# A change to a kernel

A Trainium2 kernel in raw Bass. Each change is traced through the code before it is run; then its result is given, and at the end why.

## The inputs

The reference program's inputs, by name, type and shape:

~~~text
x: float32 [12500, 16]
src: int32 [400000]
dst: int32 [400000]
edge_attr_8: float32 [400000, 8]
L1_gnn_node_enc_w0: float32 [16, 64]
L1_gnn_node_enc_b0: float32 [64]
L1_gnn_node_enc_w1: float32 [64, 64]
L1_gnn_node_enc_b1: float32 [64]
L1_gnn_node_enc_g: float32 [64]
L1_gnn_node_enc_beta: float32 [64]
L1_gnn_edge_enc_w0: float32 [8, 64]
L1_gnn_edge_enc_b0: float32 [64]
L1_gnn_edge_enc_w1: float32 [64, 64]
L1_gnn_edge_enc_b1: float32 [64]
L1_gnn_edge_enc_g: float32 [64]
L1_gnn_edge_enc_beta: float32 [64]
L1_gnn_edge_blk_w0: float32 [2, 192, 64]
L1_gnn_edge_blk_b0: float32 [2, 64]
L1_gnn_edge_blk_w1: float32 [2, 64, 64]
L1_gnn_edge_blk_b1: float32 [2, 64]
L1_gnn_edge_blk_g: float32 [2, 64]
L1_gnn_edge_blk_beta: float32 [2, 64]
L1_gnn_node_blk_w0: float32 [2, 128, 64]
L1_gnn_node_blk_b0: float32 [2, 64]
L1_gnn_node_blk_w1: float32 [2, 64, 64]
L1_gnn_node_blk_b1: float32 [2, 64]
L1_gnn_node_blk_g: float32 [2, 64]
L1_gnn_node_blk_beta: float32 [2, 64]
L1_gnn_dec_w0: float32 [64, 64]
L1_gnn_dec_b0: float32 [64]
L1_gnn_dec_w1: float32 [64, 16]
L1_gnn_dec_b1: float32 [16]
~~~

## The kernel

This version passes the check below. Parts that the changes do not touch are left out, as marked.

~~~python
from contextlib import ExitStack, contextmanager
from functools import partial
import concourse.bass as bass
from concourse import mybir
ALU = mybir.AluOpType
ACT = mybir.ActivationFunctionType
# ... lines 7 to 12 stand in the diff
N_NODES, N_EDGES, X_DIM, E_DIM, D, OUT_DIM, STEPS = 12500, 400000, 16, 8, 64, 16, 2
TILES = 4
CHUNK = TILES * P
ROUND = 2 * CHUNK
WIN = 64
# ... lines 18 to 20 left out
NODES = 2 * NT * NODE_TILE
HI = NODES // P
N_TABLE = P * -(-(N_NODES + 1) // P)
# ... lines 24 to 27 left out
XROW = 64
XG = 32
# ... lines 30 to 33 left out
QUAD = 4
FAST_ROUNDS = QUAD * -(-N_EDGES // (QUAD * ROUND))
FAST_BLOCKS = -(-FAST_ROUNDS * ROUND // BLOCK_E)
WINDOWS = -(-N_NODES // WIN)
SLOT_CHUNKS = -(-N_EDGES // CHUNK) + WINDOWS
MAX_BLOCKS = -(-SLOT_CHUNKS * CHUNK // BLOCK_E)
SLOTS = MAX_BLOCKS * BLOCK_E
MAX_ROUNDS = SLOTS // ROUND
# ... lines 42 to 44 left out
READY_LESS = 2 * READY_STEP * READY_ROUND - (UPPER + NODE_TILE)
# ... lines 46 to 53 stand in the diff
NHI = N_TABLE // P
VEC = ["edge_enc", "edge_blk0", "edge_blk1", "node_enc", "node_blk0", "node_blk1"]
EDGE_MLPS = ["edge_enc", "edge_blk0", "edge_blk1"]
# ... lines 57 to 59 left out
NVEC = DEC_B0 + 1
# ... lines 61 to 63 left out
    def sem(name):
        made.append(nc.alloc_semaphore(name=tag + name))
        return made[-1]
# ... lines 67 to 72 left out
    def back(self, k):
        q = self.b - k
        return Slot(self.m + q // QUAD, q % QUAD)
    def exists(self):
        return not isinstance(self.m, int) or self.m >= 0
# ... lines 78 to 83 left out
def wait(eng, sem, slot, per=1):
    if slot.exists():
        eng.wait_ge(sem, slot.n * per + per)
def landed(eng, sems, slot, per=16):
    if slot.exists():
        eng.wait_ge(sems[slot.b], slot.m * per + per)
def held(eng, passed):
    eng.sem_inc(passed, 1)
def every_round(pool, body, count_sb, first=0):
    for n in range(first, FAST_ROUNDS - 1):
        body(n)
    sort = pool.value_load(count_sb[0:1, 0:1], min_val=0, max_val=1)
# ... lines 96 to 107 stand in the diff
    quads = load_count(eng, count_sb, "quads")
    early = quads - 1 - (NT - 1) * LATE // QUAD
    for m in range(first):
# ... lines 111 to 131 left out
def gnn_kernel(nc, x, src, dst, edge_attr, w, out):
    with ExitStack() as ctx:
        def sb(name, shape, dt=F32):
            return ctx.enter_context(nc.sbuf_tensor(name, shape, dt))
        def dram(name, shape, dt=F32):
            return nc.dram_tensor(name, shape, dt, kind="Internal").ap()
        src_d = dram("src_slots", (SLOTS,), I32)
        dst_d = dram("dst_slots", (SLOTS,), I32)
# ... lines 140 to 145 stand in the diff
        ps_d = [dram(f"sender_part{s}", (LAST_BASE + WIN, D)) for s in range(STEPS)]
        pr_d = [dram(f"receiver_part{s}", (LAST_BASE + WIN, D)) for s in range(STEPS)]
        node_d = [dram(f"node_state{s}", (NT, P, NODE_TILE)) for s in range(STEPS)]
        x2_d = dram("node_x", (NT, P, 2 * TILES * X_DIM))
        edge_d = dram("edge_state", (MAX_ROUNDS, P, CHUNK))
        part_f = sb("part_f", [P, 1])
        part64 = sb("part64", [P, 1])
        row_f = sb("row_f", [P, P])
        row_bf = sb("row_bf", [P, P], BF16)
        ident = sb("ident", [P, P])
        mean_w = sb("mean_w", [P, P])
        eps_c = sb("eps_c", [P, 1])
        vecs = sb("vecs", [P, NVEC])
        vmean = sb("vmean", [P, NVEC])
        dec_b1 = sb("dec_b1", [P, OUT_DIM])
        enc_w0 = sb("enc_w0", [P, TILES, P])
        nenc_w0 = sb("nenc_w0", [32, P])
        w1 = {k: sb("w1_" + k, [P, P]) for k in VEC}
# ... lines 164 to 167 left out
        b1_parts = sb("b1_parts", [96, len(VEC), 8, D], BF16)
        one_bf = sb("one_bf", [96, P], BF16)
        sum_g = sb("sum_g", [XROW + XG, 1])
# ... lines 171 to 173 left out
        agg = sb("agg", [P, NODES])
        buf = dict(
            part=sb("n_part", [XROW + XG, 2, NODE_TILE]), was=sb("n_was", [P, NODE_TILE]), h=sb("n_h", [P, NODE_TILE]),
            sq=sb("n_sq", [P, 8, D]), t=sb("n_t", [P, TILES, 2, D]), new=sb("n_new", [P, NODE_TILE]), hd=sb("n_hd", [P, NODE_TILE]),
            stage=[sb(f"n_stage{q}", [P, TILES, 2, D]) for q in range(2)], xin=sb("n_xin", [P, 2, TILES, X_DIM]),
            x2=sb("n_x2", [P, 2, TILES, X_DIM]), xh=sb("n_xh", [P, 2, TILES, X_DIM]), xs=sb("n_xs", [P, 2, TILES, X_DIM]),
            hn=sb("n_hn", [P, TILES, 2, X_DIM]), ht=sb("n_ht", [32, NODE_TILE]), res=sb("n_res", [P, 2, TILES, OUT_DIM]),
            **{k: sb("n_" + k, [P, 8]) for k in ("din", "mean", "var", "dev", "red", "sd", "rs")})
        base_sb = sb("base_sb", [1, 2 * MAX_ROUNDS], I32)
        count_sb = sb("count_sb", [1, 6], I32)
        deg = sb("deg", [P, P])
        aw_raw = [sb(f"aw_raw{s}", [D, D]) for s in range(STEPS)]
        late = ctx.enter_context(semaphores(nc, "late_"))
        s_ld, s_at, take_ok = late("weights_landed"), late("attr_copied"), late("taken")
        g_in = [late(f"g_in{b}") for b in range(QUAD)]
# ... lines 189 to 233 left out
        with ExitStack() as c1:
# ... lines 235 to 242 left out
            hx = c1.enter_context(nc.sbuf_tensor("hx", [P, P, X_DIM], F32))
# ... lines 244 to 268 left out
            with nc.Block() as block:
# ... lines 270 to 324 left out
                    def step(ins):
                        k[0] += 1
                        ins.then_inc(s_c, 1)
                        dve.wait_ge(s_c, k[0])
# ... lines 329 to 373 left out
                def _(pe):
                    pe.wait_ge(s_far, 1)
                    nc.tensor.matmul(far_ps[0:1, 0:P], far[:, 0:1], ident[:, :], start=True, stop=True).then_inc(s_far_row, 1)
        sort_by_window(nc, src, dst, edge_attr, src_d, dst_d, attr_d, base_d, count_sb, row_f, part_f, ident)
# ... lines 378 to 391 stand in the diff
        ring.close()
        for s in range(STEPS):
            work = dict(nodes, mlp=f"node_blk{s}", w_in=nw0[s], w_mid=w1[f"node_blk{s}"], b1=parts_of(f"node_blk{s}"), w_agg=agg_w[s],
# ... lines 395 to 401 left out
def sort_by_window(nc, src, dst, edge_attr, src_d, dst_d, attr_d, base_d, count_sb, row_f, part_f, ident):
    with ExitStack() as ctx:
        def sb(name, shape, dt=F32):
            return ctx.enter_context(nc.sbuf_tensor("so_" + name, shape, dt))
        def ps(name):
            return ctx.enter_context(nc.psum_tensor("so_ps_" + name, [P, 512], F32))
        sem = ctx.enter_context(semaphores(nc, "so_"))
# ... lines 409 to 415 left out
        before = sb("before", [P, P])
# ... lines 417 to 435 left out
        with nc.Block() as block:
# ... lines 437 to 523 left out
            def _(dve):
                v = nc.vector
                sort = dve.value_load(count_sb[0:1, 0:1], min_val=0, max_val=1)
                with dve.If(sort > 0):
                    k = [0]
                    def step(ins):
                        k[0] += 1
                        ins.then_inc(dstep, 1)
                        dve.wait_ge(dstep, k[0])
# ... lines 533 to 561 left out
                    def place(t, first):
# ... lines 563 to 574 left out
                        v.tensor_reduce(pos_f[:, :], picked[:, :], AX_X, ALU.add).then_inc(pos_step, 1)
                        dve.wait_ge(pos_step, t * 2 + 2)
                        v.tensor_copy(pos[:, :], pos_f[:, :]).then_inc(pos_ok, 1)
                        v.tensor_tensor(cursor[:, :], cursor[:, :], more_ps[0:1, 0:W], ALU.add).then_inc(curs_ok, 1)
# ... lines 579 to 585 stand in the diff
            return ctx.enter_context(nc.sbuf_tensor("el_" + name, shape, dt))
        sem = ctx.enter_context(semaphores(nc, "el_"))
# ... lines 588 to 591 left out
        srow = sb("srow", [P, P], I32)
        drow = sb("drow", [P, P], I32)
        srow_f = sb("srow_f", [P, P])
        local_f = sb("local_f", [P, P])
# ... lines 596 to 611 stand in the diff
        zeros = sb("zeros", [P, P], BF16)
        zero_col = sb("zero_col", [P, 1])
        t_ps = ctx.enter_context(nc.psum_tensor("el_tps", [P, 512], F32))
# ... lines 615 to 617 left out
        base_in, base_made, base_turned, base_ok, rows_in, rows_f, digits, digits_ok, tr_done, lists_ok, lists_out, lo_ok, hi_ok, lo_done, hi_done, zero_ok, deg_ok = (
# ... lines 619 to 624 stand in the diff
        bc_in = [sem(f"bc_in{i}") for i in range(3)]
        half_cols = [slice(P // 2 * k, P // 2 * k + P // 2) for k in range(2)]
        per_block = BLOCK_E // ROUND
        def later(k):
            return not (isinstance(k, int) and k == 0)
        with nc.Block() as block:
# ... lines 631 to 640 left out
            def _(sp):
# ... lines 642 to 653 left out
                def store(k):
                    at = bass.ds(k, 1)
                    sp.wait_ge(lists_ok, k + 1)
# ... lines 657 to 662 stand in the diff
                                 high_c[:, k, :]).then_inc(digits_out, 16)
                def spread(r):
                    if r >= 3:
                        sp.wait_ge(hot_ok, r - 2)
# ... lines 667 to 681 left out
                for k, q in enumerate(half_cols):
                    sp.wait_ge(rows_ok, k + 1)
# ... lines 684 to 690 stand in the diff
            def _(act):
                def body(k):
# ... lines 693 to 701 stand in the diff
                    act.wait_ge(tr_done, k + 1)
                    nc.scalar.activation(idx_all[:, bass.ds(k * P, P)], t_ps[:, 0:P], ACT.Copy)
                    nc.scalar.activation(loc_all[:, bass.ds(k * P, P)], t_ps[:, P:2 * P], ACT.Copy).then_inc(lists_ok, 1)
# ... lines 705 to 723 left out
                nc.scalar.activation(agg[:, :], zero_col[:, 0:1].broadcast_to([P, NODES]), ACT.Copy).then_inc(agg_zero, 1)
# ... lines 725 to 730 stand in the diff
                v.memset(zeros[:, :], 0.0).then_inc(zero_ok, 1)
                v.memset(deg[:, :], 0.0).then_inc(zero_ok, 1)
                v.memset(zero_col[:, :], 0.0).then_inc(zero_ok, 1)
                dve.wait_ge(zero_ok, 3)
                dve.wait_ge(base_in, 32)
                v.tensor_scalar(base_f[:, :, :], base_row[:, :].rearrange("p (c t) -> p c t", t=1).broadcast_to([MAX_BLOCKS, C_BLOCK, TILES]),
                                float(LAST_BASE), -1.0, ALU.min, ALU.mult).then_inc(base_made, 1)
# ... lines 738 to 746 left out
                def high_digits(k, g, odd):
# ... lines 748 to 754 left out
# ... lines 755 to 760 stand in the diff
                        dve.wait_ge(tr_done, k)
                    v.tensor_copy(srow_f[:, :], srow[:, :]).then_inc(srow_ok, 1)
                    dve.wait_ge(digits, k + 1)
# ... lines 764 to 773 left out
                blocks = load_count(dve, count_sb, "blocks")
                for k in range(LIST_BLOCKS):
                    body(k, k % 2)
                with dve.Fori(0, (blocks - LIST_BLOCKS) // 2) as p:
# ... lines 778 to 783 stand in the diff
# ... lines 784 to 791 left out
                def step(ins):
                    k[0] += 1
                    ins.then_inc(part_step, 1)
                    dve.wait_ge(part_step, k[0])
# ... lines 796 to 802 left out
                def hot(r):
                    dve.wait_ge(bc_in[r % 3], r // 3 * 16 + 16)
                    if r >= 2:
                        dve.wait_ge(z_ok, r - 1)
                    v.tensor_scalar(hi_hot[r % 2][0:NHI, :], hi_bc[r % 3][0:NHI, :], part_f[0:NHI, 0:1], None,
                                    ALU.is_equal).then_inc(hot_ok, 1)
                def pick(r):
# ... lines 810 to 839 stand in the diff
                dve.wait_ge(scaled, LIST_BLOCKS)
            @block.tensor
            def _(pe):
# ... lines 843 to 878 left out
                def look(r):
# ... lines 880 to 886 stand in the diff
                    ins.then_inc(z_ok, 1)
# ... lines 888 to 890 left out
def norm_rows(nc, dve_step, act_step, h, t_in, sq, red, rinv, eps_c, n, var_ok=None):
# ... lines 892 to 897 left out
    ins = v.tensor_reduce(red, sq, AX_X, ALU.add)
# ... lines 899 to 908 left out
def wait_u(eng, sem, u, per=1):
    eng.wait_ge(sem, u * per + per)
class NodeTiles:
    def __init__(self, nc, sem, n_ps, more_ps, buf, agg, vecs, ident, eps_c, one_bf, mlp, w_in, w_mid, b1, w_agg=None, proj=None, tables=None,
                 x=None, x2_d=None, was_d=None, new_d=None, dec=None):
        self.nc, self.n_ps, self.buf, self.agg, self.vecs, self.ident, self.eps_c, self.one_bf = (
            nc, n_ps, buf, agg, vecs, ident, eps_c, one_bf)
        self.mlp, self.w_in, self.w_mid, self.b1, self.w_agg, self.proj, self.tables = mlp, w_in, w_mid, b1, w_agg, proj, tables
        self.x, self.x2_d, self.was_d, self.new_d, self.dec = x, x2_d, was_d, new_d, dec
        self.first, self.o_ps = w_agg is None, (n_ps, more_ps)
# ... lines 919 to 1006 left out
        self.nc.tensor.matmul(self.n_ps[:, :], self.w_in[:, :], b["was"][:, :], start=True, stop=False)
# ... lines 1008 to 1031 left out
            ins = self.nc.tensor.matmul(self.n_ps[:, P * i:P * i + P], self.buf["new"][r, P * i:P * i + P], self.proj[r, :],
                                        start=True, stop=True)
# ... lines 1034 to 1036 left out
        self.nc.tensor.matmul(self.n_ps[:, :], self.dec[0][:, :], self.buf["new"][:, :], start=True, stop=True).then_inc(self.hpre, 1)
# ... lines 1038 to 1043 left out
                ins = self.nc.tensor.matmul(self.o_ps[q][:, k:k + OUT_DIM], self.buf["hd"][r, P * i:P * i + P], self.dec[1][r, :],
                                            start=True, stop=True)
# ... lines 1046 to 1055 left out
        def step(ins):
            n[0] += 1
            ins.then_inc(self.dstep, 1)
            dve.wait_ge(self.dstep, u * per + n[0])
# ... lines 1060 to 1105 left out
        ins = v.tensor_scalar(b["new"][:, :], self.n_ps[:, :], self.col("g"), self.col("beta"), ALU.mult, ALU.add)
# ... lines 1107 to 1111 left out
        v.tensor_tensor(b["new"][:, :], b["new"][:, :], b["was"][:, :], ALU.add).then_inc(self.new_ok, 1)
    def dve_copy(self, dve, u, q):
        dve.wait_ge(self.o_ok, u * 2 + (q + 1))
        self.nc.vector.tensor_copy(self.buf["stage"][q][:, :, :, :].rearrange("p i t d -> p (i t d)"),
                                   self.n_ps[:, :]).then_inc(self.last_copied if q else self.copied, 1)
# ... lines 1117 to 1232 left out
    def dve_whole(self, dve, u, j):
# ... lines 1234 to 1242 left out
            self.dve_result(dve, u)
# ... lines 1244 to 1250 stand in the diff
        def many(k, name, shape, dt=F32):
            return [sb(f"{name}{i}", shape, dt) for i in range(k)]
        def ps(name):
            return ctx.enter_context(nc.psum_tensor("fl_" + name, [P, 512], F32))
        sem = ctx.enter_context(semaphores(nc, "fl_"))
        attr = many(QUAD, "attr", [P, 8, E_DIM])
        gx = many(QUAD, "gx", [P, TILES, 2, D + XG])
        t = many(QUAD, "t", [P, TILES, 2, D])
        ohb = many(QUAD, "ohb", [P, 8, WIN])
        e = many(QUAD, "e", [P, CHUNK])
        attr_t = many(2, "attr_t", [P, P])
        h = many(2, "h", [P, CHUNK])
# ... lines 1263 to 1282 stand in the diff
        col = lambda what: vecs[:, vcol("edge_enc", what):vcol("edge_enc", what) + 1]
        with nc.Block() as block:
            @block.sync
            def _(sp):
                def store(n):
                    if n.exists():
                        wait(sp, e_ok, n)
                        sp.dma_start(edge_d[bass.ds(n.n, 1)].rearrange("a p c -> (a p) c"), e[n.b][:, :]).then_inc(e_out[n.b], 16)
# ... lines 1291 to 1296 stand in the diff
                last = rounds_and_nodes(sp, body, count_sb, 2)
# ... lines 1298 to 1310 left out
            def _(pe):
# ... lines 1312 to 1322 left out
                def encode(n):
# ... lines 1324 to 1327 left out
                    for i in range(TILES):
                        ins = nc.tensor.matmul(h_ps[:, P * i:P * i + P], enc_w0[:, i, :], attr_t[n.half][:, :],
# ... lines 1330 to 1335 stand in the diff
                                        ident[:, :]).then_inc(turned_in, 1)
                def sums(n):
                    if not n.exists():
                        return
# ... lines 1340 to 1351 stand in the diff
                    wait(pe, e_ok, n.back(1))
                    for i in range(TILES):
                        ins = nc.tensor.transpose(t_ps[:, P * i:P * i + P], t[n.b][:, i, :, :].rearrange("p c d -> p (c d)"),
# ... lines 1355 to 1365 stand in the diff
                        rest_of_weights(n)
# ... lines 1367 to 1383 left out
                nc.tensor.matmul(y_ps[1][:, 0:D], ones_d[:, :], diag[k][:, :], start=True, stop=True).then_inc(s_rows, 1)
                pe.wait_ge(prepared, 1)
                last = rounds_and_nodes(pe, body, count_sb, 2)
# ... lines 1387 to 1407 stand in the diff
                    if not n.exists():
                        return
                    warm(ACT.Silu)
                    wait(act, pre, n)
                    wait(act, y_ok, n.back(2))
                    nc.scalar.activation(h[n.half][:, :], h_ps[:, :], ACT.Silu, bias=col("b0")).then_inc(h_ok, 1)
                    if i is not None:
# ... lines 1415 to 1433 stand in the diff
                nodes.act_end(act, done)
                held(act, passed)
            @block.vector
            def _(dve):
# ... lines 1438 to 1442 left out
                def one_hots(n):
                    if not n.exists():
                        return
# ... lines 1446 to 1456 stand in the diff
                    for to in (t[n.b][:, :, :, :], gx[n.b][:, :, :, 0:D]):
                        ins = v.tensor_tensor(to.rearrange("p i c d -> p (i c) d"), y_ps[n.half][:, :].rearrange("p (k d) -> p k d", d=D),
                                              rs[:, :].rearrange("p (k d) -> p k d", d=1).broadcast_to([P, 8, D]), ALU.mult)
                    ins.then_inc(t_ok, 1)
# ... lines 1461 to 1471 stand in the diff
                    at = [dve.value_load(base_sb[0:1, bass.ds(n.n * 2 + c, 1)], min_val=0, max_val=LAST_BASE) for c in range(2)]
# ... lines 1473 to 1480 left out
                def finish(n):
                    if not n.exists():
                        return
                    wait(dve, turned, n)
# ... lines 1485 to 1496 stand in the diff
                        rest_of_weights(n)
                k = [0]
                def step(ins):
                    k[0] += 1
                    ins.then_inc(s_c, 1)
                    dve.wait_ge(s_c, k[0])
# ... lines 1503 to 1552 left out
                for b in range(QUAD):
# ... lines 1554 to 1559 stand in the diff
                dve.wait_ge(s_ld, weights_landed)
                centre(["edge_enc"])
# ... lines 1562 to 1569 left out
                bias_parts("edge_enc", y_ps[1][:, 0:D])
                dve.sem_inc(prepared, 1)
# ... lines 1572 to 1582 stand in the diff
                    finish(last.back(k))
                nodes_again(dve, lambda u, j: nodes.dve_whole(dve, u, j), count_sb)
def edge_step(nc, idx_all, loc_all, local_d, edge_d, ps_d, pr_d, base_sb, agg, w_in, w_mid, b1_parts, one_bf, ident, row_f, part64,
              vecs, eps_c, mlp, keep, count_sb, work):
    with ExitStack() as ctx:
        tag = mlp + "_"
        def sb(name, shape, dt=F32):
            return ctx.enter_context(nc.sbuf_tensor(tag + name, shape, dt))
        def many(k, name, shape, dt=F32):
            return [sb(f"{name}{i}", shape, dt) for i in range(k)]
        def ps(name):
            return ctx.enter_context(nc.psum_tensor(tag + name, [P, 512], F32))
        sem = ctx.enter_context(semaphores(nc, tag))
# ... lines 1596 to 1599 left out
        new = many(QUAD, "new", [P, CHUNK])
# ... lines 1601 to 1606 left out
        idle = sb("idle", [P, 2])
# ... lines 1608 to 1610 left out
        t_ps, agg_ps, keys, n_ps = ps("tps"), ps("aggps"), ps("keys"), ps("nps")
        nodes = NodeTiles(sem=sem, n_ps=n_ps, more_ps=t_ps, **work)
        dlb_in, win_in, g_in, e_in, e_out = (
            [sem(f"{k}{i}") for i in range(QUAD)] for k in ("dlb_in", "win_in", "g_in", "e_in", "e_out"))
# ... lines 1615 to 1725 left out
                def warm(func):
                    k = 0 if func == ACT.Silu else 1
                    nc.scalar.activation(idle[:, k:k + 1], eps_c[:, :], func)
                def scale(n):
                    if not n.exists():
                        return
                    wait(act, y_ok, n)
                    nc.scalar.activation(sq[:, :, :].rearrange("p (c i) d -> p c (i d)", c=2), y_all, ACT.Square).then_inc(sq_ok, 1)
                    wait(act, red_ok, n)
                    nc.scalar.activation(sd[:, :], red[:, :], ACT.Sqrt, bias=eps_c[:, 0:1], scale=1.0 / D).then_inc(sd_ok, 1)
                def silu(n, i=None, j=None):
                    warm(ACT.Silu)
                    wait(act, pre, n)
                    wait(act, y_ok, n.back(2))
                    nc.scalar.activation(h[n.half][:, :], h_ps[n.half][:, :], ACT.Silu, bias=col("b0")).then_inc(h_ok, 1)
                    if i is not None:
                        nodes.act_late_silu(act, i, j)
                    warm(ACT.Sqrt)
# ... lines 1744 to 1771 left out
                def normed(n):
                    if not n.exists():
                        return
                    wait(dve, sq_ok, n)
                    v.tensor_reduce(red[:, :], sq[:, :, :], AX_X, ALU.add).then_inc(red_ok, 1)
                    wait(dve, sd_ok, n)
                    v.reciprocal(rs[:, :], sd[:, :]).then_inc(r_ok, 1)
                    wait(dve, r_ok, n)
                    v.tensor_tensor(t[n.b][:, :, :, :].rearrange("p i c d -> p c i d"), y_all.rearrange("p c (i d) -> p c i d", d=D),
                                    rs[:, :].rearrange("p (c i d) -> p c i d", c=2, d=1).broadcast_to([P, 2, TILES, D]), ALU.mult).then_inc(t_ok, 1)
# ... lines 1782 to 1837 left out
~~~

## The check

Each version is built for the chip and then run in the instruction-level simulator with its race detector on. The run must end, and the outputs must be finite and agree with the reference within bounds. A version can fail by a data race, a semaphore race, a deadlock, NaN or inf, wrong values, a read of memory that it has not written, or a refusal by the build. The simulator fills memory that was never written with NaN and refuses most reads of bytes that still belong to an earlier tile.

## Change 1, to the kernel above

~~~diff
--- before.py
+++ after.py
@@ -7,6 +7,7 @@
 AX_X = mybir.AxisListType.X
 F32 = mybir.dt.float32
 BF16 = mybir.dt.bfloat16
+F16 = mybir.dt.float16
 I32 = mybir.dt.int32
 U32 = mybir.dt.uint32
 P = 128
@@ -46,8 +47,11 @@
 NO_CHUNK = 20000
 RING = 64
 LIST_BLOCKS = 3
-EARLY = 40
-AHEAD = 46
+EARLY = 45
+AHEAD = 53
+PER = 7
+KEYS = 4 * P
+TOPS = -(-N_TABLE // KEYS)
 LO_CUTS = [0, 22, 43, 64, 86, 107, 128]
 HI_CUTS = [0, 26, 51, 77, 102, 128]
 ATTR_PIECES = N_EDGES // BLOCK_E
@@ -96,12 +100,14 @@
     with pool.If(sort > 0):
         for n in range(FAST_ROUNDS - 1, MAX_ROUNDS - 1):
             body(n)
+def ring_place(j):
+    return 2 * (j % TILES) + j // TILES
 def gather_sender_x(pool, n, gr, idx_all, table, g_in):
     if n >= QUAD:
-        pool.wait_ge(g_in[n % QUAD], n // QUAD * 128)
-    for j in range(8):
+        pool.wait_ge(g_in[n % QUAD], n // QUAD * (16 * PER))
+    for j in range(PER):
         pool.indirect_dma_start(
-            out=gr[:, n % RING, j, :], out_offset=None, in_=table,
+            out=gr[:, n % RING, ring_place(j), :], out_offset=None, in_=table,
             in_offset=bass.IndirectOffsetOnAxis(ap=idx_all[:, 8 * n + j:8 * n + j + 1].bitcast(U32), axis=0),
         ).then_inc(g_in[n % QUAD], 16)
 def rounds_and_nodes(eng, body, count_sb, first=1):
@@ -140,6 +146,7 @@
         attr_d = dram("attr_slots", (2 * SLOTS, E_DIM))
         base_d = dram("window_base", (2 * MAX_ROUNDS,), I32)
         local_d = dram("local_dst", (SLOTS,), BF16)
+        key_d = dram("src_low_keys", (SLOTS,), F16)
         digit_d = dram("src_high_digits", (LIST_BLOCKS * BLOCK_E // ROUND, ROUND), BF16)
         xh_d = dram("normed_x", (N_TABLE, X_DIM))
         xg_d = dram("sender_x", (N_TABLE, X_DIM))
@@ -378,14 +385,15 @@
         idx_all = sb("idx_all", [P, MAX_ROUNDS * 8], I32)
         loc_all = sb("loc_all", [P, MAX_ROUNDS * 8], BF16)
         ring = ctx.enter_context(ExitStack())
-        gr = ring.enter_context(nc.sbuf_tensor("gather_ring", [P, RING, 8, X_DIM], F32))
-        edge_lists(nc, src_d, dst_d, base_d, local_d, digit_d, xh_d, xg_d, base_sb, deg, row_f, row_bf, part_f, ident, count_sb, agg,
+        gr = ring.enter_context(nc.sbuf_tensor("gather_ring", [P, RING, PER, X_DIM], F32))
+        x_parts = ring.enter_context(nc.sbuf_tensor("sender_x_parts", [P, 3, KEYS // P, TOPS * X_DIM], BF16))
+        edge_lists(nc, src_d, dst_d, base_d, local_d, key_d, x_parts, digit_d, xh_d, xg_d, base_sb, deg, row_f, row_bf, part_f, ident, count_sb, agg,
                    idx_all, loc_all, gr, g_in, edge_attr, attr_d, s_at, weight_parts)
         raw = dict(w1=w1, wmean=wmean, vecs=vecs, vmean=vmean, mean_w=mean_w, ew0=ew0, aw_raw=aw_raw, agg_w=agg_w, b1_parts=b1_parts,
                    one_bf=one_bf, sum_g=sum_g, s_ld=s_ld, weights_landed=16 * n_ld[0])
         parts_of = lambda mlp: b1_parts[:, VEC.index(mlp), :, :].rearrange("p j d -> p (j d)")
         nodes = dict(nc=nc, buf=buf, agg=agg, vecs=vecs, ident=ident, eps_c=eps_c, one_bf=one_bf)
-        first_layer(nc, idx_all, loc_all, gr, g_in, take_ok, attr_d, xg_d, edge_d, base_sb, agg, enc_w0, w1["edge_enc"], parts_of("edge_enc"), one_bf, sum_g, ident,
+        first_layer(nc, idx_all, loc_all, gr, g_in, take_ok, key_d, x_parts, part_f, buf, attr_d, xg_d, edge_d, base_sb, agg, enc_w0, w1["edge_enc"], parts_of("edge_enc"), one_bf, sum_g, ident,
                     row_f, vecs, eps_c, count_sb, raw, s_at, dict(
                         nodes, mlp="node_enc", w_in=nenc_w0, w_mid=w1["node_enc"], b1=parts_of("node_enc"), x=x, x2_d=x2_d,
                         new_d=node_d[0], proj=proj_w[0], tables=(ps_d[0], pr_d[0])))
@@ -579,7 +587,7 @@
                     place(0, True)
                     with dve.Fori(1, N_TILES) as t:
                         place(t, False)
-def edge_lists(nc, src_d, dst_d, base_d, local_d, digit_d, xh_d, xg_d, base_sb, deg, row_f, row_bf, part_f, ident, count_sb, agg, idx_all, loc_all,
+def edge_lists(nc, src_d, dst_d, base_d, local_d, key_d, x_parts, digit_d, xh_d, xg_d, base_sb, deg, row_f, row_bf, part_f, ident, count_sb, agg, idx_all, loc_all,
                gr, g_in, edge_attr, attr_d, s_at, weight_parts):
     with ExitStack() as ctx:
         def sb(name, shape, dt=F32):
@@ -596,16 +604,18 @@
         local_bf = sb("local_bf", [P, P], BF16)
         s_lo = sb("s_lo", [P, P], I32)
         s_hi = sb("s_hi", [P, P], I32)
+        s_key = sb("s_key", [P, P], I32)
+        key_h = sb("key_h", [P, P], F16)
         n_lo, n_hi = len(LO_CUTS) - 1, len(HI_CUTS) - 1
         most_lo, most_hi = (max(b - a for a, b in zip(cuts, cuts[1:])) for cuts in (LO_CUTS, HI_CUTS))
         lo_b = sb("lo_b", [P, P, 2], BF16)
         hi_b = sb("hi_b", [P, P, 2], BF16)
         high_c = sb("high_c", [P, LIST_BLOCKS, P], BF16)
-        hx = sb("hx", [P, P, X_DIM])
+        hx = x_parts[:, :, :, :].rearrange("p k c m -> p (k c m)")[:, 0:2 * P * X_DIM].bitcast(F32).rearrange("p (q d) -> p q d", d=X_DIM)
         rs, left = sb("rs", [P, P]), sb("left", [P, P])
         r_parts = sb("r_parts", [P, 3, P], BF16)
         hi_bc = [sb(f"hi_bc{i}", [P, ROUND], BF16) for i in range(3)]
-        lo_i, lo_e, fac = sb("lo_i", [P, EARLY * 8], I32), sb("lo_e", [P, EARLY * 8]), sb("fac", [P, EARLY * 8])
+        lo_i, lo_e, fac = sb("lo_i", [P, EARLY * 8], I32), sb("lo_e", [P, EARLY * 8]), sb("fac", [P, EARLY * PER])
         unsummed = sb("unsummed", [P, 2, 8, P], BF16)
         one_lo = [sb(f"one_lo{i}", [P, most_lo * P], BF16) for i in range(2)]
         one_hi = [sb(f"one_hi{i}", [P, most_hi * NHI], BF16) for i in range(2)]
@@ -619,6 +629,8 @@
             sem(k) for k in ("base_in", "base_made", "base_turned", "base_ok", "rows_in", "rows_f", "digits", "digits_ok", "transposed", "lists_ok", "lists_out",
                              "lo_ok", "hi_ok", "lo_done", "hi_done", "zero_ok", "deg_ok"))
         passed, agg_zero = sem("passed"), sem("agg_zero")
+        stage_ok, table_in, part_cut, part_left = (sem(k) for k in ("stage_ok", "table_in", "part_cut", "part_left"))
+        halves_of = [one_lo[i][:, 0:2 * 2 * TOPS * X_DIM].bitcast(F32).rearrange("p (c h d) -> p c h d", c=2, d=X_DIM) for i in range(2)]
         split_ok, digits_out, hx_in, most_ok, root_ok, inverse_ok, rows_ok, rows_out, part_step, parts_ok, hot_ok, z_ok, picked_ok, lo_step, scaled, srow_ok = (
             sem(k) for k in ("split_ok", "digits_out", "hx_in", "most_ok", "root_ok", "inverse_ok", "rows_ok", "rows_out", "part_step",
                              "parts_ok", "hot_ok", "z_ok", "picked_ok", "lo_step", "scaled", "srow_ok"))
@@ -657,6 +669,8 @@
                     held(sp, passed)
                     sp.dma_start(local_d.rearrange("(k t p) -> k t p", p=P, t=P)[at].rearrange(
                         "a t p -> (a t) p"), local_bf[:, :]).then_inc(lists_out, 16)
+                    sp.dma_start(key_d.rearrange("(k t p) -> k t p", p=P, t=P)[at].rearrange(
+                        "a t p -> (a t) p"), key_h[:, :]).then_inc(lists_out, 16)
                 def store_digits(k):
                     sp.wait_ge(split_ok, k + 1)
                     sp.dma_start(digit_d[per_block * k:per_block * k + per_block, :].rearrange("r (t p) -> (r t) p", p=P),
@@ -684,7 +698,7 @@
                     sp.dma_start(xg_d.rearrange("(p q) c -> p q c", q=P)[:, q, :], hx[0:NHI, q, :]).then_inc(rows_out, 16)
                 for r in range(3, EARLY):
                     spread(r)
-                sp.wait_ge(lists_out, blocks * 16)
+                sp.wait_ge(lists_out, blocks * 32)
                 held(sp, passed)
                 sp.wait_ge(rows_out, 32)
             @block.scalar
@@ -693,9 +707,11 @@
                     act.wait_ge(rows_in, k * 32 + 32)
                     if later(k):
                         act.wait_ge(tr_done, k)
-                        act.wait_ge(lists_out, k * 16)
+                        act.wait_ge(lists_out, k * 32)
                     else:
                         act.wait_ge(zero_ok, 3)
+                    act.wait_ge(digits, k + 1)
+                    nc.scalar.activation(key_h[:, :], s_key[:, :], ACT.Copy)
                     nc.scalar.activation(local_f[:, :], drow[:, :], ACT.Identity, bias=minus_base[:, bass.ds(k, 1)]).then_inc(rows_f, 1)
                     act.wait_ge(rows_f, k + 1)
                     nc.scalar.activation(local_bf[:, :], local_f[:, :], ACT.Copy)
@@ -725,6 +741,22 @@
                 act.wait_ge(agg_zero, 1)
                 act.wait_ge(most_ok, 1)
                 nc.scalar.activation(rs[:, :], rs[:, :], ACT.Sqrt).then_inc(root_ok, 1)
+                act.wait_ge(stage_ok, 1)
+                act.wait_ge(rows_out, 32)
+                whole = N_TABLE // KEYS
+                table_v = xg_d[0:whole * KEYS, :].rearrange("(h c p) d -> c p h d", p=P, c=KEYS // P)
+                rest_v = xg_d[whole * KEYS:, :].rearrange("(c p) d -> c p d", p=P)
+                for c in range(KEYS // P):
+                    act.dma_start(halves_of[c // 2][:, c % 2, 0:whole, :], table_v[c]).then_inc(table_in, 16)
+                for c in range(N_TABLE % KEYS // P):
+                    act.dma_start(halves_of[0][:, c, whole, :], rest_v[c]).then_inc(table_in, 16)
+                act.wait_ge(table_in, 16 * (KEYS // P + N_TABLE % KEYS // P))
+                for i in range(3):
+                    for half in range(2):
+                        if i:
+                            act.wait_ge(part_left, 2 * i - 1 + half)
+                        nc.scalar.activation(x_parts[:, i, 2 * half:2 * half + 2, :].rearrange("p c m -> p (c m)"),
+                                             halves_of[half].rearrange("p c h d -> p (c h d)"), ACT.Copy).then_inc(part_cut, 1)
             @block.vector
             def _(dve):
                 v = nc.vector
@@ -755,6 +787,9 @@
                     one_hot(one_hi[(g + odd) % 2], hi_b, NHI, HI_CUTS[g], HI_CUTS[g + 1]).then_inc(hi_ok, 1)
                 def body(k, odd):
                     dve.wait_ge(rows_in, k * 32 + 32)
+                    if later(k):
+                        dve.wait_ge(rows_f, k)
+                    v.tensor_scalar(s_key[:, :], srow[:, :], KEYS - 1, None, ALU.bitwise_and)
                     v.tensor_scalar(s_lo[:, :], srow[:, :], 127, None, ALU.bitwise_and)
                     v.tensor_scalar(s_hi[:, :], srow[:, :], 7, None, ALU.logical_shift_right).then_inc(digits, 1)
                     if later(k):
@@ -778,6 +813,7 @@
                     for q in range(2):
                         body(p * 2 + (LIST_BLOCKS + q), (LIST_BLOCKS + q) % 2)
                 dve.wait_ge(deg_ok, 1)
+                v.memset(halves_of[1][:, :, N_TABLE // KEYS:, :], 0.0).then_inc(stage_ok, 1)
                 v.tensor_copy(deg[0:NHI, :], d_ps[0:NHI, 0:P]).then_inc(zero_ok, 1)
                 dve.wait_ge(zero_ok, 4)
                 v.tensor_scalar(rs[:, :], deg[:, :], 1.0, None, ALU.max).then_inc(most_ok, 1)
@@ -810,30 +846,38 @@
                     dve.wait_ge(z_ok, r + 1)
                     if r >= 2:
                         dve.wait_ge(picked_ok, r - 1)
-                    for j in range(8):
-                        at = 8 * r + j
+                    for j in range(PER):
+                        at, to = 8 * r + j, PER * r + ring_place(j)
                         ins = v.scalar_tensor_tensor(unsummed[:, r % 2, j, :], row_f[:, :], lo_e[:, at:at + 1],
                                                      z_ps[r % 2][:, j // TILES, P * (j % TILES):P * (j % TILES) + P], ALU.is_equal, ALU.mult,
-                                                     accum_out=fac[:, at:at + 1])
+                                                     accum_out=fac[:, to:to + 1])
                     ins.then_inc(picked_ok, 1)
+                def rest_of_table(i, half):
+                    dve.wait_ge(part_cut, 2 * i + half + 1)
+                    left = halves_of[half].rearrange("p c h d -> p (c h d)")
+                    v.tensor_tensor(left, left, x_parts[:, i, 2 * half:2 * half + 2, :].rearrange("p c m -> p (c m)"),
+                                    ALU.subtract).then_inc(part_left, 1)
                 def scale(k):
                     first, last = per_block * k, min(per_block * k + per_block, EARLY)
                     dve.wait_ge(picked_ok, last)
                     for b in range(QUAD):
-                        dve.wait_ge(g_in[b], last // QUAD * 128)
+                        dve.wait_ge(g_in[b], (last + QUAD - 1 - b) // QUAD * (16 * PER))
                     rows = gr[:, first:last, :, :].rearrange("p r j c -> p (r j) c")
-                    v.tensor_tensor(rows, rows, fac[:, 8 * first:8 * last].rearrange("p (r j) -> p r j", j=1).broadcast_to(
-                        [P, 8 * (last - first), X_DIM]), ALU.mult).then_inc(scaled, 1)
+                    v.tensor_tensor(rows, rows, fac[:, PER * first:PER * last].rearrange("p (r j) -> p r j", j=1).broadcast_to(
+                        [P, PER * (last - first), X_DIM]), ALU.mult).then_inc(scaled, 1)
                 dve.wait_ge(lists_ok, LIST_BLOCKS)
                 v.tensor_scalar(lo_i[:, :], idx_all[:, 0:EARLY * 8], P - 1, None, ALU.bitwise_and).then_inc(lo_step, 1)
                 dve.wait_ge(lo_step, 1)
                 v.tensor_copy(lo_e[:, :], lo_i[:, :]).then_inc(lo_step, 1)
                 dve.wait_ge(lo_step, 2)
+                cuts = {EARLY - 13: (0, 0), EARLY - 12: (0, 1), EARLY - 9: (1, 0), EARLY - 8: (1, 1)}
                 hot(0)
                 for r in range(EARLY):
                     if r + 1 < EARLY:
                         hot(r + 1)
                     pick(r)
+                    if r in cuts:
+                        rest_of_table(*cuts[r])
                     if r % per_block == 2 and r > per_block:
                         scale(r // per_block - 1)
                 scale(LIST_BLOCKS - 1)
@@ -880,7 +924,7 @@
                     pe.wait_ge(hot_ok, r + 1)
                     if r >= 2:
                         pe.wait_ge(picked_ok, r - 1)
-                    for j in range(8):
+                    for j in range(PER):
                         for i in range(3):
                             ins = nc.tensor.matmul(z_ps[r % 2][:, j // TILES, P * (j % TILES):P * (j % TILES) + P],
                                                    hi_hot[r % 2][0:NHI, P * j:P * j + P], r_parts[0:NHI, i, :], start=i == 0, stop=i == 2)
@@ -1244,7 +1288,7 @@
         else:
             self.dve_copy(dve, u, 0)
             self.dve_copy(dve, u, 1)
-def first_layer(nc, idx_all, loc_all, gr, g_in, take_ok, attr_d, xg_d, edge_d, base_sb, agg, enc_w0, w_mid, b1_parts, one_bf, sum_g, ident, row_f, vecs, eps_c, count_sb, raw, s_at, work):
+def first_layer(nc, idx_all, loc_all, gr, g_in, take_ok, key_d, x_parts, part_f, buf, attr_d, xg_d, edge_d, base_sb, agg, enc_w0, w_mid, b1_parts, one_bf, sum_g, ident, row_f, vecs, eps_c, count_sb, raw, s_at, work):
     with ExitStack() as ctx:
         def sb(name, shape, dt=F32):
             return ctx.enter_context(nc.sbuf_tensor("fl_" + name, shape, dt))
@@ -1263,20 +1307,30 @@
         sq = sb("sq", [P, 8, D])
         red, sd, rs = (sb(k, [P, 8]) for k in ("red", "sd", "rs"))
         idle = sb("idle", [P, 2])
-        at_ps, agg_ps, t_ps, keys = ps("atps"), ps("aggps"), ps("tps"), ps("keys")
+        at_ps, agg_ps, t_ps, x_ps = ps("atps"), ps("aggps"), ps("tps"), ps("xps")
+        keys = agg_ps[:, 2 * WIN:3 * WIN]
+        low_key = many(QUAD, "low_key", [P, P], F16)
+        low_hot = [buf["was"][:, KEYS // 2 * k:KEYS // 2 * k + KEYS // 2].bitcast(BF16) for k in range(2)]
+        top_i, top_f = buf["hd"][:, 0:MAX_ROUNDS].bitcast(I32), buf["hd"][:, 0:MAX_ROUNDS]
+        part4 = sb("part4", [P, KEYS // P])
+        of_top = sb("of_top", [P, TOPS, X_DIM])
         h_ps, n_ps = ps("hps"), ps("nps")
         y_ps = [ps("yps0"), ps("yps1")]
         nodes = NodeTiles(sem=sem, n_ps=n_ps, more_ps=None, **work)
         attr_in, e_out = ([sem(f"{k}{i}") for i in range(QUAD)] for k in ("attr_in", "e_out"))
         passed = sem("passed")
+        key_in = [sem(f"key_in{i}") for i in range(QUAD)]
+        hot_ok, looked, of_top_ok, x_ok = (sem(k) for k in ("hot_ok", "looked", "of_top_ok", "x_ok"))
         s_c, s_vm, s_diag, s_rows, prepared = (sem(k) for k in ("const_step", "vec_means", "diagonals", "vector_rows", "prepared"))
-        part_bf, rest_b = sb("part_bf", [P, len(VEC) * D], BF16), sb("rest_b", [P, len(VEC) * D])
-        ones_d = sb("ones_d", [D, P])
-        diag = many(len(VEC), "diag", [D, D])
-        carry = many(STEPS, "carry", [D, XROW + XG])
+        spare = [b[:, :, :, :].rearrange("p i t d -> p (i t d)") for b in buf["stage"]]
+        rest_b, ones_d = spare[0][:, 0:len(VEC) * D], spare[0][0:D, len(VEC) * D:len(VEC) * D + P]
+        part_bf = spare[1][:, 0:len(VEC) * D // 2].bitcast(BF16)
+        carry = [spare[1][0:D, len(VEC) * D // 2 + (XROW + XG) * s:len(VEC) * D // 2 + (XROW + XG) * (s + 1)] for s in range(STEPS)]
+        diag = [buf["new"][0:D, D * k:D * k + D] for k in range(len(VEC))]
         zeroed, turned_in, attr_ok, pre, h_ok, y_ok, sq_ok, red_ok, sd_ok, r_ok, t_ok, turned, e_ok, oh_ok, sum_ok, one_added, added = (
             sem(k) for k in ("zeroed", "turned_in", "attr_ok", "pre", "h_ok", "y_ok", "sq_ok", "red_ok", "sd_ok", "r_ok", "t_ok",
                              "turned", "e_ok", "oh_ok", "sum_ok", "one_added", "added"))
+        key_v = key_d.rearrange("(r j p) -> r j p", j=8, p=P)
         attr_v = attr_d.rearrange("(r j p) c -> r p j c", p=P, j=8)
         w1, wmean, vmean, mean_w, ew0, aw_raw, agg_w, s_ld, weights_landed = (raw[k] for k in ("w1", "wmean", "vmean", "mean_w", "ew0", "aw_raw", "agg_w", "s_ld", "weights_landed"))
         all_b1 = raw["b1_parts"]
@@ -1291,6 +1345,8 @@
                 def body(n, i=None, j=None):
                     wait(sp, turned_in, n.back(4))
                     sp.dma_start(attr[n.b][:, :, :], attr_v[bass.ds(unsorted + n.n, 1)].rearrange("a p j c -> (a p) j c")).then_inc(attr_in[n.b], 16)
+                    wait(sp, hot_ok, n.back(4))
+                    sp.dma_start(low_key[n.b][:, :], key_v[bass.ds(n.n, 1), PER, :].broadcast_to([P, P])).then_inc(key_in[n.b], 16)
                     store(n.back(6))
                 unsorted = sp.value_load(count_sb[0:1, 5:6], min_val=0, max_val=MAX_ROUNDS)
                 sp.wait_ge(s_at, 16 * (ATTR_PIECES + 2))
@@ -1330,6 +1386,7 @@
                                                start=True, stop=True)
                     ins.then_inc(pre, 1)
                 def turn_in(n):
+                    wait(pe, attr_ok, n.back(1))
                     landed(pe, attr_in, n)
                     held(pe, passed)
                     nc.tensor.transpose(at_ps[0:64, 0:P], attr[n.b][:, :, :].rearrange("p j c -> p (j c)"),
@@ -1340,12 +1397,23 @@
                     wait(pe, t_ok, n)
                     wait(pe, added, n.back(1))
                     wait(pe, take_ok, n)
+                    wait(pe, x_ok, n)
                     for c in range(2):
                         to = agg_ps[0:XROW + XG, WIN * c:WIN * c + WIN]
                         for i in range(TILES):
                             ins = nc.tensor.matmul(to, gx[n.b][:, i, c, :], ohb[n.b][:, c * TILES + i, :],
                                                    start=i == 0, stop=i == TILES - 1)
                     ins.then_inc(sum_ok, 1)
+                def look(n):
+                    if not n.exists():
+                        return
+                    wait(pe, hot_ok, n)
+                    wait(pe, x_ok, n.back(1))
+                    for c in range(KEYS // P):
+                        for k in range(3):
+                            ins = nc.tensor.matmul(x_ps[:, 0:TOPS * X_DIM], low_hot[n.half][:, P * c:P * c + P], x_parts[:, k, c, :],
+                                                   start=c == 0 and k == 0, stop=c == KEYS // P - 1 and k == 2)
+                    ins.then_inc(looked, 1)
                 def turn(n):
                     if not n.exists():
                         return
@@ -1355,11 +1423,13 @@
                                                   ident[:, :])
                     ins.then_inc(turned, 1)
                 def body(n, i=None, j=None):
+                    turn_in(n)
                     second(n.back(2))
                     encode(n.back(1))
-                    turn_in(n)
+                    wait(pe, oh_ok, n.back(2))
                     sums(n.back(4))
                     turn(n.back(4))
+                    look(n.back(2))
                     if i is not None:
                         nodes.pe_late(pe, i, j)
                     elif isinstance(n.m, int):
@@ -1387,21 +1457,28 @@
                 second(last.back(2))
                 encode(last.back(1))
                 for k in (4, 3, 2, 1):
+                    if k > 2:
+                        wait(pe, oh_ok, last.back(k - 2))
                     sums(last.back(k))
                     turn(last.back(k))
                     if k == 4:
                         second(last.back(1))
+                    if k > 2:
+                        look(last.back(k - 2))
                 nodes_again(pe, lambda u, j: nodes.pe_whole(pe, u, j), count_sb)
             @block.scalar
             def _(act):
                 def warm(func):
                     k = 0 if func == ACT.Silu else 1
                     nc.scalar.activation(idle[:, k:k + 1], eps_c[:, :], func)
-                def scale(n):
+                def square(n):
                     if not n.exists():
                         return
                     wait(act, y_ok, n)
                     nc.scalar.activation(sq[:, :, :].rearrange("p k d -> p (k d)"), y_ps[n.half][:, :], ACT.Square).then_inc(sq_ok, 1)
+                def root(n):
+                    if not n.exists():
+                        return
                     wait(act, red_ok, n)
                     nc.scalar.activation(sd[:, :], red[:, :], ACT.Sqrt, bias=eps_c[:, 0:1], scale=1.0 / D).then_inc(sd_ok, 1)
                 def silu(n, i=None, j=None):
@@ -1415,19 +1492,21 @@
                         nodes.act_late_silu(act, i, j)
                     warm(ACT.Sqrt)
                 def body(n, i=None, j=None):
-                    scale(n.back(2))
+                    square(n.back(2))
+                    silu(n.back(1), i, j)
+                    root(n.back(2))
                     if i is not None:
                         if i == BEHIND:
                             wait(act, added, n.back(BEHIND))
                         nodes.act_late(act, i, j)
-                    silu(n.back(1), i, j)
-                    if i is not None:
                         nodes.act_late_dma(act, i, j)
                 nodes.act_begin(act)
                 last = rounds_and_nodes(act, body, count_sb, 2)
-                scale(last.back(2))
+                square(last.back(2))
                 silu(last.back(1))
-                scale(last.back(1))
+                root(last.back(2))
+                square(last.back(1))
+                root(last.back(1))
                 wait(act, added, last.back(1))
                 held(act, passed)
                 done = nodes_again(act, lambda u, j: nodes.act_whole(act, u, j), count_sb)
@@ -1446,11 +1525,14 @@
                     v.tensor_tensor(ohb[n.b][:, :, :], keys[:, 0:WIN].rearrange("p (j w) -> p j w", j=1).broadcast_to([P, 8, WIN]),
                                     loc_all[:, bass.ds(n.n * 8, 8)].rearrange("p (j w) -> p j w", w=1).broadcast_to([P, 8, WIN]),
                                     ALU.is_equal).then_inc(oh_ok, 1)
-                def normed(n):
+                def squares(n):
                     if not n.exists():
                         return
                     wait(dve, sq_ok, n)
                     v.tensor_reduce(red[:, :], sq[:, :, :], AX_X, ALU.add).then_inc(red_ok, 1)
+                def scaled(n):
+                    if not n.exists():
+                        return
                     wait(dve, sd_ok, n)
                     v.reciprocal(rs[:, :], sd[:, :]).then_inc(r_ok, 1)
                     wait(dve, r_ok, n)
@@ -1461,11 +1543,29 @@
                 def take(n):
                     if not n.exists():
                         return
-                    landed(dve, g_in, n, 128)
+                    landed(dve, g_in, n, 16 * PER)
                     held(dve, passed)
-                    v.tensor_copy(gx[n.b][:, :, :, D:D + X_DIM].rearrange("p i c d -> p c i d"),
+                    v.tensor_copy(gx[n.b][:, :, :, D:D + X_DIM].rearrange("p i c d -> p (i c) d")[:, 0:PER, :],
                                   gr[:, bass.ds((n.m & (RING // QUAD - 1)) * QUAD + n.b, 1), :, :].rearrange(
-                                      "p a (c i) d -> p (a c) i d", i=TILES)).then_inc(take_ok, 1)
+                                      "p a j d -> p (a j) d")).then_inc(take_ok, 1)
+                def hot(n):
+                    if not n.exists():
+                        return
+                    landed(dve, key_in, n)
+                    wait(dve, looked, n.back(2))
+                    for c in range(KEYS // P):
+                        ins = v.tensor_scalar(low_hot[n.half][:, P * c:P * c + P], low_key[n.b][:, :], part4[:, c:c + 1], None, ALU.is_equal)
+                    ins.then_inc(hot_ok, 1)
+                def select(n):
+                    if not n.exists():
+                        return
+                    wait(dve, looked, n)
+                    v.scalar_tensor_tensor(of_top[:, :, :], row_f[:, 0:TOPS].rearrange("p (h d) -> p h d", d=1).broadcast_to([P, TOPS, X_DIM]),
+                                           top_f[:, bass.ds(n.n, 1)], x_ps[:, 0:TOPS * X_DIM].rearrange("p (h d) -> p h d", d=X_DIM),
+                                           ALU.is_equal, ALU.mult).then_inc(of_top_ok, 1)
+                    wait(dve, of_top_ok, n)
+                    v.tensor_reduce(gx[n.b][:, TILES - 1, 1, D:D + X_DIM], of_top[:, :, :].rearrange("p h d -> p d h"), AX_X,
+                                    ALU.add).then_inc(x_ok, 1)
                 def add_sums(n):
                     if not n.exists():
                         return
@@ -1485,12 +1585,15 @@
                     landed(dve, e_out, n.back(4))
                     v.tensor_scalar(e[n.b][:, :], t_ps[:, :], col("g"), col("beta"), ALU.mult, ALU.add).then_inc(e_ok, 1)
                 def body(n, i=None, j=None):
+                    select(n.back(3))
                     attr_copy(n)
                     one_hots(n.back(2))
-                    normed(n.back(2))
+                    hot(n.back(1))
+                    squares(n.back(2))
                     add_sums(n.back(4))
                     finish(n.back(4))
                     take(n.back(3))
+                    scaled(n.back(2))
                     if i is not None:
                         nodes.dve_late(dve, i, j)
                     elif isinstance(n.m, int):
@@ -1554,6 +1657,11 @@
                     step(v.memset(gx[b][:, :, :, D + X_DIM:], 0.0))
                     step(v.memset(gx[b][:, :, :, D + ONE_AT:D + ONE_AT + 1], 1.0))
                 step(v.tensor_copy(keys[:, 0:WIN], row_f[:, 0:WIN]))
+                for c in range(KEYS // P):
+                    step(v.tensor_scalar(part4[:, c:c + 1], part_f[:, :], float(P * c), None, ALU.add))
+                step(v.tensor_scalar(top_i, idx_all[:, :].rearrange("p (r j) -> p r j", j=8)[:, :, PER:].rearrange("p r j -> p (r j)"),
+                                     KEYS.bit_length() - 1, None, ALU.logical_shift_right))
+                step(v.tensor_copy(top_f, top_i))
                 step(v.memset(ones_d[:, :], 1.0))
                 step(v.memset(one_bf[:, :], 1.0))
                 step(v.memset(all_b1[:, :, :, :], 0.0))
@@ -1572,11 +1680,16 @@
                 nodes.dve_begin(dve)
                 last = rounds_and_nodes(dve, body, count_sb, 2)
                 for k in (2, 1):
+                    select(last.back(k + 1))
+                    if k == 2:
+                        hot(last.back(1))
                     one_hots(last.back(k))
-                    normed(last.back(k))
-                    take(last.back(k + 1))
+                    squares(last.back(k))
                     add_sums(last.back(k + 2))
                     finish(last.back(k + 2))
+                    take(last.back(k + 1))
+                    scaled(last.back(k))
+                select(last.back(1))
                 take(last.back(1))
                 for k in (2, 1):
                     add_sums(last.back(k))
~~~

### Trace

1. The diff, in order.
 - Constants: `F16`, `EARLY` 45, `AHEAD` 53, `PER` 7, `KEYS` 512, and `TOPS` = ceil(12544/512) = 25.
 - Gather: seven columns per round, placed by `ring_place`; a round counts 112 on `g_in`.
 - DRAM `key_d`; ring `gr` [P,64,7,16]; new `x_parts` [P,3,4,400] BF16, with `hx` as a view inside it.
 - `edge_lists`: `s_key`, `key_h`; `lists_out` goes 32 per block; the table is loaded into `one_lo` memory and cut into three BF16 parts (`stage_ok`, `table_in`, `part_cut`, `part_left`).
 - `first_layer`: `keys` moves into `agg_ps`, `x_ps` takes its bank, scratch moves into `buf`; new `hot`, `look`, `select`; PE, ACT and DVE bodies are reordered.

2. Gather places. j = 0..6 gives 0,2,4,6,1,3,5; j=7 would be 7. `take` views `gx` as (i c), place 2i+c, and copies 0:7. The missing place is i=3, c=1, exactly where `select` writes `gx[n.b][:, TILES - 1, 1, ...]`. `fac` uses the same placing.

3. `scale` counts. last=16 gives 4 for every b. last=45 gives 12, 11, 11, 11, matching rounds 0..44. Could round 45's gather on `g_in[1]` fill the count 11*112? Its issuer first waits for `n // QUAD * (16 * PER)` = 11*112, so no. Scales run at r=18, r=34 and the end: three, as `scaled` expects. `AHEAD` 53 exceeds the 48 listed rounds, but its use is left out. A wait for the scaled table would follow the whole list phase, since ACT's root comes after its blocks. The ring has 64 places.

4. Key list. DVE writes `s_key` before the `s_hi` instruction that increments `digits`; ACT waits `digits, k + 1` and copies to `key_h`. DVE overwrites `s_key` in block k only after `rows_f` k, incremented by an ACT instruction following the `key_h` copy on a strict FIFO. `key_h` is rewritten after `lists_out` 32k, both stores complete. A cycle? digits(k) → ACT(k) → rows_f → digits(k+1); SP's store k-1 needs `lists_ok` k from the preceding ACT trip. None appears. Values up to 511 are exact in F16.

5. Table staging. `one_lo` holds 2816 BF16 per partition; 1600 are used, viewed as 800 fp32 = 2*25*16. DVE's memset follows `deg_ok`, and ACT's DMAs follow `stage_ok` and `rows_out` 32. Whole tops are 24; the remainder is 256 rows, c=0,1, in `halves_of[0]`; the memset fills top 24 of `halves_of[1]`. Six DMAs give 96, the full amount waited for. `hx` needs 4096 BF16 places of 4800, and its stores have landed before ACT writes `x_parts`.

6. Cutting. ACT i=0 gives `part_cut` 1,2. DVE at r=32,33 waits 1,2 and gives `part_left` 1,2. ACT i=1 waits 1,2 and gives 3,4; DVE at r=36,37 waits 3,4 and gives 3,4. ACT i=2 waits 3,4. SP's two row stores precede its later spreads, so DVE blocking at r=32 cannot stop them. The chain closes.

7. Could NaN rows in the table spoil a one-hot product, 0 times NaN? `xg_d` is stored over all NHI*128 = 12544 rows, and the absent half-top is zeroed. The initial fill of `xh_d` beyond node 12500 is left out, so it cannot be charged.

8. Round arithmetic. `low_hot` takes 256 fp32 columns per half = 512 BF16, filling `was`. `look` contracts low key 128c+p against the table row of that key, 12 matmuls in one group, 400 of the bank's 512 columns. `select` keeps top `idx >> 9`, at most 24, multiplies one SBUF input by one PSUM input, and reduces over h. Three BF16 parts keep x to fp32 accuracy.

9. `top_i` covers 496 columns of `hd`. Its read takes column 7 of all MAX_ROUNDS of `idx_all`, while ACT writes only `blocks` blocks; a fast run needs 25 of 31. Is the rest unwritten? The printed lines hold no fill of `idx_all`. The read is int32, shifted and converted, so NaN bits become finite integers in columns that no round selects. A checker of bytes could object; NaN filling would not propagate. This stays a doubt. The in-place `top_f` copy has equal addresses, and `step` separates it from the shift.

10. Bank sharing of `keys` with the sums. PE body n waits `oh_ok` n-2 before sums(n-4). DVE reads `keys` next for n-1, only after add_sums(n-4), which takes that round's sums. In the tail, sums(last-4) follows oh(last-2), sums(last-3) follows oh(last-1), and one_hots(last-1) follows add_sums(last-4). The Trainium skill (PSUM) states that a starting matmul clears bits, not data, and the written columns 0:128 leave 128:192 intact.

11. Cycle test at trip n. PE turn_in(n) needs attr_ok(n-1) from the preceding DVE trip. DVE select(n-3) needs looked(n-3), from PE trip n-1. hot(n-1) needs looked(n-3) too. squares(n-2) needs ACT square(n-2), ahead of silu. sums(n-4) needs x_ok and take_ok of n-4, both from DVE trip n-1. look(n-2) needs hot_ok(n-2) (DVE n-1) and x_ok(n-3), first in DVE n. scaled(n-2) needs root(n-2), after silu(n-1), whose pre(n-1) comes early in PE n. No cycle in edge work.

12. Tail. DVE: select(last-3), hot(last-1), ..., take(last-3), scaled(last-2); then select(last-2), fed by PE's k=4 look; then scaled(last-1) and select(last-1), fed by k=3's look(last-1). ACT squares last-1 after root(last-2), which waited `red_ok`, so `sq` is free. sums(last-1) waits for x_ok(last-1), delivered. All close.

13. WAR cases. `gx` place 7 of slot n is rewritten after add_sums(n-4) consumed `sum_ok`. `x_ps` is freed by `x_ok` n-1. `low_key` is refilled after hot_ok n-4; `low_hot` after looked n-2. `attr_t` half n was read by encode(n-2), ahead of turn_in(n) on PE.

14. ACT's late node work: `act_late_silu` now precedes `act_late` in a trip, and the `BEHIND` wait moves with `act_late`. Whether a late stage needs the old order is in omitted lines.

15. Scratch in `buf`. `rest_b` plus `ones_d` fill 512 columns; `part_bf` takes 0:192, `carry` 192:384, `diag` 384 of `new`. Preparation and `rest_of_weights` sit in trips with no late node work. The first layer passes neither `dec` nor `was_d`, so `hd` and `was` should be idle; the guards are omitted.

16. Space. `edge_lists` shrinks slightly. `first_layer` grows about 3 KB: +9600-4096+2640, less about 5120 of moved scratch. The total cannot be formed.

17. Weighing: no printed line breaks an order or a value. The riskiest new access is DVE's read of `keys` in the sums' bank, closed by `wait(pe, oh_ok, n.back(2))` and add_sums. Residual doubts are the wide `idx_all` read, the ACT order of node work, and space. The forecast is a pass.

Verdict before the run: it passes the check (chance of passing: 73 in 100).

### Result

The version read memory that it had not written, or went out of bounds.

~~~text
RuntimeError: Attempt to read data for sbuf tensor idx_all (id: 116) accessed memory that's potentially conflicting with
  - hx (line 250, 
~~~

## Trying a fix

Step 9 found it: the message's `idx_all` read is likely the `top_i` shift, and the unfilled columns still belong to an earlier `hx` (id 116 is `idx_all`; line 250 is `hx`'s; the text is cut). Every column needs a write before ACT's lists.

~~~diff
--- before.py
+++ after.py
@@ -761,4 +761,5 @@
             def _(dve):
                 v = nc.vector
+                v.memset(idx_all[:, :].bitcast(F32), 0.0)
                 v.memset(zeros[:, :], 0.0).then_inc(zero_ok, 1)
                 v.memset(deg[:, :], 0.0).then_inc(zero_ok, 1)
~~~

The memset covers all 3968 columns, so the 496 read by `top_i` are written. ACT waits for `zero_ok` 3 before block 0, and the memset precedes all three increments on DVE, so lists land after it. No count or space changes; zero bits are the same in both dtypes. Remaining risk: a second fault hidden behind this early stop, in the new round code, late node order or scratch guards. Chance of passing: 77 in 100.

The patched version failed with a data race.

~~~text
RaceCondition: Single-core race (core 0)
WRITE(fl_idle) without proper synchronization with prior op WRITE(fl_idle) which is Activation instruction #254, but this WRITE is only synchronized with Activation instructions through #253.
Prior Instruction I-17753 : ACT Activation out=[dt.float32@fl_idle_set+1:[[2, 128], [1, 1]]] in=[dt.float32@eps_c_set:[[1, 128], [1, 1]], 0, 1, 0] func=ActivationFunctionType.Sqrt 
Current Instruction I-17759 : ACT Activation out=[dt.float32@fl_idle_set+1:[[2, 128], [1, 1]]] in=[dt.float32@eps_c_set:[[1, 128], [1, 1]], 0, 1, 0] func=ActivationFunctionType.Sqrt 
~~~

### A second try, on top of the first

The first fault is gone; one that it hid shows. The message names two Sqrt activations of ACT, both writing `fl_idle` column 1; ACT knows itself done only through #253, the one before #254. They are `warm(ACT.Sqrt)` in successive trips. `silu(n-1)` increments `h_ok`, then warms; `square(n-1)` waits `y_ok`, which covers that `h_ok` only. The old `scale(n-1)` also waited `red_ok`, whose `sq_ok` follows the warm, before the next `silu`. The change moves that wait into `root`, behind `silu(n)`. A repair must part writes that lie a trip apart. Alternating the column by `n.half` does: two trips apart, the `red_ok` wait of the root between covers the older write, and `root` keeps its place. Column 0 is ordered by `h_ok` and `y_ok`.

~~~diff
--- before.py
+++ after.py
@@ -1308,5 +1308,5 @@
         sq = sb("sq", [P, 8, D])
         red, sd, rs = (sb(k, [P, 8]) for k in ("red", "sd", "rs"))
-        idle = sb("idle", [P, 2])
+        idle = sb("idle", [P, 3])
         at_ps, agg_ps, t_ps, x_ps = ps("atps"), ps("aggps"), ps("tps"), ps("xps")
         keys = agg_ps[:, 2 * WIN:3 * WIN]
@@ -1470,6 +1470,5 @@
             @block.scalar
             def _(act):
-                def warm(func):
-                    k = 0 if func == ACT.Silu else 1
+                def warm(func, k=0):
                     nc.scalar.activation(idle[:, k:k + 1], eps_c[:, :], func)
                 def square(n):
@@ -1492,5 +1491,5 @@
                     if i is not None:
                         nodes.act_late_silu(act, i, j)
-                    warm(ACT.Sqrt)
+                    warm(ACT.Sqrt, 1 + n.half)
                 def body(n, i=None, j=None):
                     square(n.back(2))
~~~

Sqrt warms of rounds n and n-2 share a column, and `root(n-2)`, in the trip between their `silu` calls or at the latest before the next one, waits a `red_ok` that covers the older warm; the tail keeps this spacing. No semaphore count changes, and `idle` grows by 4 bytes per partition. The early stop left most of the round code untested, the late node order on ACT above all, so a further race remains possible. Chance of passing: 66 in 100.

The patched version passed the check.

The run confirms that both refusals are gone, in the simulator only, since nothing was run on a chip. The patch quiets the check: no kept round uses the zeroed columns, and no printed line reads `idle`. "Every column needs a write" is false: of `idx_all`, only column 7 of unlisted rounds did. "A repair must part writes" is too strong, as an added wait would serve. PE's `h_ok` wait was guessed from left-out lines. The change stays whole.

## Why change 1 failed

The check's own rule decides the first fault: most reads of bytes that still belong to an earlier tensor are refused, whatever becomes of the value. A fast run lists FAST_BLOCKS = 25 blocks, so 3200 of 3968 columns are written; 96 of the last 768 are read. Before the change the printed reads of `idx_all` went by column, as in `gather_sender_x`, or took its first EARLY * 8 columns.

The second rule is the race detector's: two writes of ACT to the same bytes need a wait or an explicit drain between them that covers the first, even for scratch that nothing reads.

On a chip the stale words would only be read, shifted and converted to finite numbers. `select` reads `top_f[:, bass.ds(n.n, 1)]` for executed rounds only, and in a fast run those lie inside the written blocks. By the code only the checker objects (not run on a chip).

The trace in hindsight. Step 9 had the right read and the right numbers: "ACT writes only `blocks` blocks; a fast run needs 25 of 31". It noted that "A checker of bytes could object", but weighed the read by whether NaN would propagate, although the check refuses this read whatever becomes of the value. `idx_all[:, :]` beside `bass.ds(k * P, P)` shows that columns no list had filled are read on a fast run; that they overlap the earlier `hx` is known only from the message. Step 17 kept it as a residual doubt beside "no printed line breaks an order or a value".

No step visited `warm`. Step 11 placed `square` ahead of `silu` and `root` behind it, and tested that order for cycles; step 12 used the `red_ok` wait for `sq` alone. Neither asked which ACT writes that wait had also ordered. The first try's run flagged those writes, and the patched version, which alternates the Sqrt column by `n.half`, passed. The recounts in steps 3, 8 and 16 hold.

To carry over. When a change adds a read of a whole array that was filled block by block up to a run-time count, compare the columns read with the columns written on the shortest run. The simulator refuses most reads of the unwritten rest where its bytes still belong to an earlier tensor, even if no result depends on it. When a change moves a wait, list every pair of writes that it used to separate, scratch included.
